# A change to a kernel

A Trainium2 kernel in Tile. Each change is traced through the code before it is run; then its result is given, and at the end why.

## The inputs

The reference program's inputs, by name, type and shape:

~~~text
x: float32 [6250, 512]
src: int32 [100000]
dst: int32 [100000]
L0_gnn_W_self1: float32 [512, 512]
L0_gnn_W_neigh1: float32 [512, 512]
L0_gnn_b1: float32 [512]
L0_gnn_W_self2: float32 [512, 512]
L0_gnn_W_neigh2: float32 [512, 512]
L0_gnn_b2: float32 [512]
L0_ffn_Wg: float32 [512, 8]
L0_ffn_W1: float32 [8, 512, 512]
L0_ffn_b1: float32 [8, 512]
L0_ffn_W2: float32 [8, 512, 512]
L0_ffn_b2: float32 [8, 512]
L0_ffn_gamma: float32 [8, 512]
L0_ffn_beta: float32 [8, 512]
~~~

## The kernel

This version passes the check below. Parts that the changes do not touch are left out, as marked.

~~~python
from contextlib import ExitStack
from math import ceil, floor, sqrt
import concourse.bass as bass
import concourse.tile as tile
from concourse import mybir
from concourse._compat import with_exitstack
from concourse.masks import make_identity
F32 = mybir.dt.float32
I32 = mybir.dt.int32
U32 = mybir.dt.uint32
BF16 = mybir.dt.bfloat16
AF = mybir.ActivationFunctionType
OP = mybir.AluOpType
AX = mybir.AxisListType
PSUM = bass.MemoryType.PSUM
DRAM = bass.MemoryType.DRAM
P = 128
# ... lines 18 to 24 left out
def bcast(ap, n):
    return bass.AP(tensor=ap.tensor, offset=ap.offset, ap=[[0, P], [1, n]])
# ... lines 27 to 34 left out
def gnn_moe(ctx, tc, x, src, dst, Ws1, Wn1, gb1, Ws2, Wn2, gb2, Wg, W1, b1, W2, b2, gamma, beta, out):
    nc = tc.nc
    N, D = x.shape
    E = src.shape[0]
    NE = Wg.shape[1]
    C = D // P
    H = W1.shape[2]
    HC = H // P
    KD = C * H
    NB = (N + P - 1) // P
    rows = [min(P, N - b * P) for b in range(NB)]
    NT_E = (E + P - 1) // P
    NCH = (NT_E + TS - 1) // TS
# ... lines 48 to 51 left out
    dram = ctx.enter_context(tc.tile_pool(name="dram", bufs=1, space=DRAM))
# ... lines 53 to 57 left out
    consts = ctx.enter_context(tc.tile_pool(name="consts", bufs=1, side="left"))
    ident = consts.tile([P, P], F32, name="ident")
    make_identity(nc, ident)
    def iota(shape, name, pattern, base=0, mult=0):
        t = consts.tile(shape, F32, name=name)
        nc.gpsimd.iota(t, pattern=pattern, base=base, channel_multiplier=mult,
# ... lines 64 to 66 left out
    iota_p = iota([P, 1], "iota_p", [[0, 1]], mult=1)
    ones = consts.tile([P, P], F32, name="ones")
    nc.vector.memset(ones, 1.0)
# ... lines 70 to 75 left out
    eps = consts.tile([P, 1], F32, name="eps")
    nc.vector.memset(eps, EPS)
    deg = consts.tile([P, NB], F32, name="deg")
    rcnt = consts.tile([P, NB], F32, name="rcnt")
# ... lines 80 to 100 left out
    def turn_edges(raw, pps, dT, name, k0, m, t):
# ... lines 102 to 104 left out
        nc.tensor.transpose(pd[:, :m], f[:m], ident[:m, :m])
        return lambda: nc.vector.tensor_copy((dT if name == "d" else srcT)[:, k0 : k0 + m], pd[:, :m])
    def edge_tables(prep, pps, dT):
        if NCH * TS > NT_E:
            nc.vector.memset(dT[:, NT_E:], -1.0)
        pb = pps.tile([P, NCH], F32, name="pd")
        nc.tensor.matmul(pb, ones[0:1, :], dT.rearrange("p (c j) -> p j c", j=TS)[0:1, 0], start=True, stop=True)
        at = prep.tile([P, NCH], F32, name="at")
        nc.vector.tensor_copy(at, pb)
        nc.vector.tensor_tensor(
            rel[:, : NCH * TS].rearrange("p (c j) -> p c j", j=TS), dT.rearrange("p (c j) -> p c j", j=TS),
            at.rearrange("p (c o) -> p c o", o=1).to_broadcast([P, NCH, TS]), OP.subtract)
# ... lines 117 to 121 left out
    def edges_for_loops(prep):
        left = NT_E * P - E
        if left:
            for to, filler in ((dpad, -1), (spad, 0)):
                pad = prep.tile([1, P], I32, name=f"pad{-filler}")
                nc.gpsimd.memset(pad, filler)
                nc.gpsimd.dma_start(to[E:].rearrange("(o e) -> o e", o=1), pad[:, :left])
        nc.gpsimd.dma_start(dpad[:E], dst)
        nc.gpsimd.dma_start(spad[:E], src)
    def norm_stats(pool, t, n):
        st = pool.tile([P, 6], F32, name="st")
        nc.vector.bn_stats(st[:n], t)
        mv = pool.tile([P, 2], F32, name="mv")
        nc.vector.bn_aggr(mv[:n], st[:n])
        rs = pool.tile([P, 1], F32, name="rs")
        nc.scalar.activation(rs[:n], mv[:n, 1:2], AF.Sqrt, bias=eps[:n], scale=1.0)
        nc.vector.reciprocal(rs[:n], rs[:n])
        return mv, rs
    def transposed(pool, psp, t, func, n=P, out=None, bufs=2):
        pt = psp.tile([P, C, P], F32, name="pt")
        for c in range(C):
            nc.tensor.transpose(pt[:, c, :n], t[:n, c * P : (c + 1) * P], ident[:n, :n])
        tT = pool.tile([P, C, P], F32, name="tT", bufs=bufs) if out is None else out
        nc.scalar.activation(tT[:, :, :n], pt[:, :, :n], func)
        return tT
    def sums(z, pool, pap, room, pn, finish, ring, nring, each=None):
# ... lines 148 to 155 left out
        def gather(i):
            if i < nslot:
                for t in tiles[i]:
                    gathered[t] = ring()
                    nc.gpsimd.indirect_dma_start(
                        out=gathered[t], out_offset=None, in_=z[:, :],
                        in_offset=bass.IndirectOffsetOnAxis(ap=srcT[:, t : t + 1], axis=0))
        def build(i):
# ... lines 164 to 173 left out
            if pn is not None and j:
# ... lines 175 to 179 left out
        def add(i):
            g, j = divmod(i, TS)
            if pa[0] is None:
                pa[0] = pap.tile([P, D], F32, name="pa", bufs=2)
            for q, t in enumerate(tiles[i]):
                nc.tensor.matmul(pa[0][q * SW : (q + 1) * SW], hots[i][:, q], gathered.pop(t), start=(j == 0),
                                 stop=(j == TS - 1 or t == NT_E - 1), tile_position=(0, q * SW))
        def close(i):
            g = i // TS
            k = len(tiles[i]) * SW
            st = pool.tile([P, D], F32, name="st_", bufs=most)
            nc.scalar.copy(st[:k], pa[0][:k])
            strips[g] = st, k
            pa[0] = None
            if pn is not None:
# ... lines 195 to 198 left out
            for b in range(NB):
                if reach[b][1] == g:
                    at(i + 1, "mid", lambda b=b: prepare(b))
                    at(i + 1, "post", lambda b=b: take_out(i + 1, b))
        def prepare(b):
            for g in range(reach[b][0], reach[b][1] + 1):
# ... lines 205 to 208 left out
                if pn is not None:
                    sels_h[b, g] = pool.tile([P, P], BF16, name="sel_h", bufs=most)
                    nc.vector.tensor_copy(sels_h[b, g][:k], sels[b, g][:k])
        def take_out(i, b):
            a, z = reach[b]
            ps = room()
            for g in range(a, z + 1):
                st, k = strips[g]
                sel = sels.pop((b, g))
                nc.tensor.matmul(ps, sel[:k], st[:k], start=(g == a), stop=(g == z))
                if pn is not None:
                    nc.tensor.matmul(pn[:, 1], sels_h.pop((b, g))[:k], counts[g][:k], start=(g == a), stop=(g == z))
            for behind, place, what in finish(b, ps) if pn is None else finish(b, ps, pn[:, 1]):
# ... lines 222 to 227 left out
        while i < nslot or any(k[0] >= i for k in due):
            gather(i + ahead)
            if each is not None:
# ... lines 231 to 235 left out
            for what in due.pop((i, "mid"), ()):
# ... lines 237 to 240 left out
            for what in due.pop((i, "post"), ()):
                what()
            i += 1
    big = consts.tile([P, NB * D], F32, name="big")
    w1 = big[:, : NE * KD]
    NW = NE * KD // D
    def part(i):
        return big[:, i * D : (i + 1) * D]
    b_ctx = ExitStack()
    lay = b_ctx.enter_context(tc.tile_pool(name="lay", bufs=1, side="left"))
    NS = 3 * NB // 4
    xnT = [part(b).rearrange("p (c n) -> p c n", c=C) for b in range(NB)]
    if rows[-1] < P:
# ... lines 254 to 258 left out
    def load_b(b, name):
        t = lay.tile([P, D], F32, name=name)
        nc.scalar.dma_start(t, bcast(b, D))
        return t
    with tc.tile_pool(name="l0", bufs=3, side="right") as pool, \
            tc.tile_pool(name="prep", bufs=1, side="right") as prep, \
            tc.tile_pool(name="l0p", bufs=2, space=PSUM) as psp:
        batch = []
        for lo, hi in ((NS, NB), (0, NS)):
            full = hi if rows[hi - 1] == P else hi - 1
            at = lo
            while at < full:
# ... lines 271 to 277 left out
        where, spread, turned, made = {}, {}, {}, []
        def load(i):
            if i < len(batch):
                b0, m = batch[i]
                n = rows[b0]
# ... lines 283 to 286 left out
        def stats(b):
            n = rows[b]
            st = pool.tile([P, 6], F32, name="st")
            nc.vector.bn_stats(st[:n], where[b][0][:n])
            mv = pool.tile([P, 2], F32, name="mv")
            nc.vector.bn_aggr(mv[:n], st[:n])
            rs = pool.tile([P, 1], F32, name="rs")
            nc.scalar.activation(rs[:n], mv[:n, 1:2], AF.Sqrt, bias=eps[:n], scale=1.0)
            spread[b] = mv, rs
        def norm(b):
            n = rows[b]
            mv, rs = spread.pop(b)
            xt, xns, t = where.pop(b)
            xn = xns[:, t]
            nc.vector.reciprocal(rs[:n], rs[:n])
            nc.vector.tensor_scalar(xn[:n], xt[:n], mv[:n, 0:1], rs[:n], op0=OP.subtract, op1=OP.mult)
# ... lines 303 to 307 left out
            for c in range(C):
                nc.tensor.transpose(turned[b][:, c, :n], xn[:n, c * P : (c + 1) * P], ident[:n, :n])
        def keep(b):
            n = rows[b]
            nc.scalar.activation(xnT[b][:, :, :n], turned.pop(b)[:, :, :n], AF.Copy)
        def own(b):
            ps = psp.tile([P, D], F32, name="pm", bufs=3)
            for c in range(C):
                nc.tensor.matmul(ps, xnT[b][:, c], ws1[:, c], start=(c == 0), stop=(c == C - 1))
            made.append((b, ps))
        def add_bias():
            b, ps = made.pop(0)
            nc.vector.tensor_add(part(b), ps, bb1)
# ... lines 321 to 328 left out
        NE1 = NB - NS
        when = [8 + j * (NB - 8) // NE1 for j in range(NE1)]
        with tc.manual_schedule(engines=HAND):
            for k in range(NB + 5):
                if k < NB:
# ... lines 334 to 343 left out
                if 0 <= k - 1 < NB:
                    norm(order[k - 1])
                if k >= 4 and raws:
                    nearly = turn_edges(prep, psp, dT, *raws.pop(0))
                if 0 <= k - 4 < NB:
                    keep(order[k - 4])
                if k in when:
                    own(order[when.index(k)])
            while made:
                add_bias()
    lay = b_ctx.enter_context(tc.tile_pool(name="lay2", bufs=1, side="left"))
# ... lines 355 to 357 left out
    h1T = dram.tile([NS, P, D], F32, name="h1T")
    with tc.tile_pool(name="s1", bufs=2, side="right") as pool, \
            tc.tile_pool(name="s1a", bufs=1, space=PSUM) as pap, \
            tc.tile_pool(name="s1p", bufs=2, space=PSUM) as psp:
        LATE = 4
        late = []
        def layer1(b, pa, pd):
            n = rows[b]
            r = slice(b * P, b * P + n)
            own = {}
            def project(ph, tT, w, start, stop):
                for c in range(C):
                    nc.tensor.matmul(ph, tT[:, c], w[:, c], start=(start and c == 0), stop=(stop and c == C - 1))
            def u0():
                ps = psp.tile([P, D], F32, name="pm")
                project(ps, xnT[b], ws1, True, True)
                nc.vector.tensor_add(part(b), ps, bb1)
            def u1():
                own["aT"] = transposed(pool, psp, own["a"], AF.Copy)
            def u2():
                ph = psp.tile([P, D], F32, name="pm")
                project(ph, own["aT"], wn1, True, True)
                own["h"] = pool.tile([P, D], F32, name="h")
                nc.vector.scalar_tensor_tensor(own["h"], ph, rcnt[:, b : b + 1], part(b), op0=OP.mult, op1=OP.add)
            def u3():
                own["hT"] = transposed(pool, psp, own["h"], AF.Relu, out=xnT[b] if b >= NB - LATE else None)
                if b < NS:
                    nc.sync.dma_start(h1T[b], own["hT"].rearrange("p c n -> p (c n)"))
            def u4():
                pz = psp.tile([P, D], F32, name="pm")
                project(pz, own["hT"], wn2, True, True)
                t = pool.tile([P, D], F32, name="z")
                nc.scalar.copy(t, pz)
                nc.sync.dma_start(z2[r], t[:n])
            def u5():
                ps = psp.tile([P, D], F32, name="pm")
                project(ps, own["hT"], ws2, True, True)
                t = pool.tile([P, D], F32, name="s")
                nc.vector.tensor_add(t, ps, bb2)
# ... lines 397 to 399 left out
            nc.vector.reciprocal(rcnt[:, b : b + 1], rcnt[:, b : b + 1])
            own["a"] = pool.tile([P, D], F32, name="a")
            nc.scalar.copy(own["a"], pa)
            e = (b - 5) // 4
            if b >= 5 and (b - 5) % 4 == 0 and e < NE:
                nc.sync.dma_start(w1[:, e * KD : (e + 1) * KD].rearrange("p (c h) -> p c h", c=C),
                                  W1[e].rearrange("(c p) h -> p c h", p=P))
            if b >= NB - LATE:
                late.append(u5)
            return ([(1, "post", u0)] if b < NS else []) + [
                (1, "mid", u1), (2, "mid", u2), (3, "mid", u3), (4, "mid", u4)
            ] + ([(5, "post", u5)] if NS <= b < NB - LATE else [])
        with tc.manual_schedule(engines=HAND):
            sums(xn_d, pool, pap, lambda: pap.tile([P, D], F32, name="ps"),
# ... lines 414 to 418 left out
    with tc.tile_pool(name="chk", bufs=1, side="right") as pool, \
            tc.tile_pool(name="chkp", bufs=1, space=PSUM) as psp:
# ... lines 421 to 423 left out
        nc.tensor.matmul(pt, total, ones[:, :NDEG], start=True, stop=True)
# ... lines 425 to 427 left out
    wp = ctx.enter_context(tc.tile_pool(name="wp", bufs=1, side="left"))
    wg = wp.tile([P, C, NE], F32, name="wg")
    nc.scalar.dma_start(wg, Wg.rearrange("(c p) e -> p c e", p=P))
    w2 = wp.tile([P, NE * KD], F32, name="w2")
    def load_w2(e):
        nc.sync.dma_start(w2[:, e * KD : (e + 1) * KD].rearrange("p (c d) -> p c d", c=HC),
                          W2[e].rearrange("(c p) d -> p c d", p=P))
    R = NB * P + P
    NT = (2 * N + NE * (P - 1)) // P
    NT0 = (2 * N + P - 1) // P
    SLOTS = NE * R + (NT - NT0) * P
    TAKE = [NB // 3, 27 * NB // 49, 38 * NB // 49]
    upto_n = [(2 * b * P - NE * (P - 1)) // P for b in TAKE]
    n0 = [0] + upto_n
# ... lines 442 to 447 stand in the diff
    accs = dram.tile([N, D], F32, name="accs")
    rt = ctx.enter_context(tc.tile_pool(name="rt", bufs=1, side="left"))
    slot = rt.tile([P, NB, 2], I32, name="slot")
    slotf = rt.tile([P, NB, 2], F32, name="slotf")
    wts = rt.tile([P, NB, 2], F32, name="wts")
    eqs = rt.tile([P, NB, 2, NE], BF16, name="eqs")
    off = rt.tile([1, NT], I32, name="off")
    eof = rt.tile([1, NT], I32, name="eof")
    fill = rt.tile([P, NE], F32, name="fill")
    first = rt.tile([P, NE], F32, name="first")
    gone = rt.tile([P, NE], F32, name="gone")
    closed = rt.tile([P, len(LEVEL), NE], F32, name="closed")
    shift = rt.tile([P, NTAKE, NE], F32, name="shift")
    bound = rt.tile([P, NTAKE, NE], F32, name="bound")
    b1T = rt.tile([P, NE * HC], F32, name="b1T")
    tri = rt.tile([P, P], BF16, name="tri")
    nc.vector.tensor_scalar(first, iota_row[:, :NE], float(R), None, op0=OP.mult)
    nc.vector.tensor_copy(fill, first)
    nc.vector.memset(gone, 0.0)
    nc.vector.tensor_scalar(tri, iota_row[:, :P], iota_p, None, op0=OP.is_gt)
    if rows[-1] < P:
        nc.vector.memset(eqs[:, NB - 1], 0.0)
        nc.vector.memset(slotf[:, NB - 1], 0.0)
# ... lines 471 to 491 stand in the diff
        nc.vector.tensor_scalar(hi, lo, -3.0, None, op0=OP.is_gt)
        nc.vector.tensor_scalar(lo, lo, 0.0, None, op0=OP.is_le)
        nc.vector.tensor_mul(pick_e, lo, hi)
    def free_of(inst, group, keep=()):
        tc.declare_no_dep(inst.ins, group=group, reason="distinct rows", keep=keep)
        tc.add_to_no_dep_group(group, inst.ins)
    tick = rt.tile([1, 1], F32, name="tick")
    def apart():
        nc.gpsimd.memset(tick, 0.0)
    def choose(pool, lg, n, eq):
        top = pool.tile([P, 8], F32, name="top")
        nc.vector.max(top[:n], lg[:n])
# ... lines 504 to 507 left out
        for k in range(2):
            nc.vector.tensor_scalar(eq[:n, k], iota_row[:n, :NE], tf[:n, k : k + 1], None, op0=OP.is_equal)
# ... lines 510 to 513 left out
    def weights(d, n, w):
        nc.vector.tensor_scalar(d[:n, 0:1], d[:n, 1:2], 1.0, None, op0=OP.add)
        nc.vector.reciprocal(w[:n, 0:1], d[:n, 0:1])
        nc.vector.tensor_mul(w[:n, 1:2], d[:n, 1:2], w[:n, 0:1])
    def gates_of(pool, eq, w, n):
        g2 = pool.tile([P, 2, NE], F32, name="g2")
        for k in range(2):
            nc.vector.tensor_scalar(g2[:n, k], eq[:n, k], w[:n, k : k + 1], None, op0=OP.mult)
        gates = pool.tile([P, NE], F32, name="gates")
        nc.vector.tensor_add(gates[:n], g2[:n, 0], g2[:n, 1])
        return gates
# ... lines 525 to 534 left out
    def take_up(pool, c, on, table):
        last = c == len(TAKE)
        k = (NT if last else n0[c + 1]) - n0[c]
        cnt = tiles_of(pool, "cnt", P - 1 if last else 0)
        ends = [gone] + ([closed[:, l] for l in range(len(LEVEL))] if last else []) + [cnt]
# ... lines 540 to 542 left out
        before = pool.tile([P, m + 1], F32, name="before")
        on.memset(before[:, 0:1], 0.0)
        base = pool.tile([P, m + 1], F32, name="base")
        for l, (at, lo, hi) in enumerate(lists):
# ... lines 547 to 551 left out
            on.tensor_scalar(base[:, s], base[:, s], float(P), None, op0=OP.mult)
            on.tensor_add(base[:, s], base[:, s], first)
            on.tensor_scalar(shift[:, at], base[:, s], -1.0, float(n0[c] * P), op0=OP.mult, op1=OP.add)
# ... lines 555 to 564 left out
        on.tensor_tensor(
            ge, iota_row[0:1, :k].rearrange("p (o k) -> p o k", o=1).to_broadcast([1, ne, k]),
            before[0:1, :ne].rearrange("p (e o) -> p e o", o=1).to_broadcast([1, ne, k]), OP.subtract)
        on.tensor_scalar(ge, ge, 0.0, None, op0=OP.is_ge)
        ef = pool.tile([1, k], F32, name="ef")
        def total(v):
            g = table("gev", ne, k)
            on.tensor_tensor(
                g, ge, v[0:1, :ne].rearrange("p (e o) -> p e o", o=1).to_broadcast([1, ne, k]), OP.mult)
            if on is nc.vector:
# ... lines 575 to 577 left out
            while h > 1:
# ... lines 579 to 585 left out
        on.tensor_scalar(pos, iota_row[0:1, :k], float(P), None, op0=OP.mult)
        on.tensor_add(pos, pos, ef)
        on.tensor_copy(off[:, n0[c] : n0[c] + k], pos)
        def to_bound(at, n):
            on.tensor_scalar(bound[:, at], n, float(P), None, op0=OP.mult)
            on.tensor_add(bound[:, at], bound[:, at], first)
        if last:
            for l in range(len(LEVEL)):
                to_bound(c + l, closed[:, l])
            return
        left = pool.tile([P, NE], F32, name="left")
        on.tensor_scalar(left, before[:, :NE], -1.0, float(k), op0=OP.mult, op1=OP.add)
        on.tensor_tensor(left, left, have, OP.min)
        on.tensor_scalar(left, left, 0.0, None, op0=OP.max)
        on.tensor_add(gone, gone, left)
        to_bound(c, gone)
    def places(room, yrow):
        m = NB * 2
        on = nc.gpsimd
        eq = eqs.rearrange("p b k e -> p (b k) e")
        sf = slotf.rearrange("p b k -> p (b k)")
        def of(v, f):
            t = room[:, : m * NE].rearrange("p (s e) -> p s e", e=NE)
            on.tensor_tensor(t, eq, v.rearrange("p (o e) -> p o e", o=1).to_broadcast([P, m, NE]), OP.mult)
            h = NE
            while h > 2:
# ... lines 612 to 632 left out
    class Up:
        def __init__(self, i, pool, psp, keep=True):
            self.i, self.pool, self.psp, self.keep = i, pool, psp, keep
        def fetch(self):
            insts, o = read(off, self.i, [ENG.SP], SLOTS - P)
            self.xg = self.pool.tile([P, D], F32, name="xg")
            inst = nc.sync.dma_start(self.xg, xs[bass.ds(o, P), :])
            tc.add_to_no_dep_group("xs", inst.ins)
        def turn_x(self):
            self.xT = transposed(self.pool, self.psp, self.xg, AF.Copy,
                                 out=self.pool.tile([P, C, P], F32, name="xgT", bufs=1))
        def times(self):
            _, self.e = read(eof, self.i, [ENG.PE, ENG.DVE], NE - 1)
            ph = self.psp.tile([P, D], F32, name="ph")
            for c in range(C):
                nc.tensor.matmul(ph, self.xT[:, c], w1[:, bass.ds(self.e * KD + c * D, D)],
                                 start=(c == 0), stop=(c == C - 1))
            self.h = self.pool.tile([P, H], F32, name="h", bufs=1)
            nc.scalar.copy(self.h, ph)
        def turn_h(self):
            pt = self.psp.tile([P, HC, P], F32, name="pt")
            for c in range(HC):
                nc.tensor.transpose(pt[:, c], self.h[:, c * P : (c + 1) * P], ident)
            hT = self.pool.tile([P, HC, P], F32, name="hT", bufs=1)
            for c in range(HC):
                nc.vector.tensor_scalar(hT[:, c], pt[:, c], b1T[:, bass.ds(self.e * HC + c, 1)], 0.0,
                                        op0=OP.add, op1=OP.max)
# ... lines 660 to 665 stand in the diff
        b1r = pool.tile([NE * HC, P], F32, name="b1r")
        nc.sync.dma_start(b1r, b1.rearrange("e (c p) -> (e c) p", p=P))
        pt = psp.tile([P, NE * HC], F32, name="pt")
        nc.tensor.transpose(pt, b1r, ident[: NE * HC, : NE * HC])
        nc.vector.tensor_copy(b1T, pt)
    with tc.tile_pool(name="s2", bufs=2, side="right") as pool, \
            tc.tile_pool(name="take", bufs=1, side="right") as taking, \
            tc.tile_pool(name="s2a", bufs=1, space=PSUM) as pap, \
            tc.tile_pool(name="s2p", bufs=2, space=PSUM) as psp:
        own = {}
        ready = {}
        at_slot = [0]
        nring = [0]
        ws2 = w2[:, 16 * D : 20 * D].rearrange("p (c d) -> p c d", c=C)
        nc.scalar.dma_start(ws2, Ws2.rearrange("(c p) f -> p c f", p=P))
        bb2 = w2[:, 20 * D : 21 * D]
        nc.scalar.dma_start(bb2, bcast(gb2, D))
        shares = {}
        def fetch_h1(q):
            if q < NS:
                shares[q] = w2[:, (21 + q % 3) * D : (22 + q % 3) * D]
                nc.sync.dma_start(shares[q], h1T[q])
        def share_of(q):
            hT = shares.pop(q).rearrange("p (c n) -> p c n", c=C)
            ps = psp.tile([P, D], F32, name="ph")
            for c in range(C):
                nc.tensor.matmul(ps, hT[:, c], ws2[:, c], start=(c == 0), stop=(c == C - 1))
            t = w2[:, (24 + q % 2) * D : (25 + q % 2) * D]
            nc.vector.tensor_add(t, ps, bb2)
            nc.sync.dma_start(s2[q * P : (q + 1) * P], t)
# ... lines 696 to 710 stand in the diff
                own[b] = xa, sa
        def route(b, pa):
            n = rows[b]
            r = slice(b * P, b * P + n)
            acc, a = own.pop(b)
            eq = eqs[:, b]
            t = {}
            def turn():
# ... lines 719 to 731 stand in the diff
                d = choose(pool, lg, n, eq)
                t["m"] = pool.tile([P, NE], BF16, name="m")
                nc.vector.tensor_add(t["m"][:n], eq[:n, 0], eq[:n, 1])
# ... lines 735 to 741 stand in the diff
                nc.vector.tensor_add(rk[:n], pr[:n, 0], fill[:n])
                nc.vector.tensor_add(fill, pr[:, 1], fill)
                if b + 1 in LEVEL:
                    nc.vector.tensor_copy(closed[:, LEVEL.index(b + 1)], tiles_of(pool, "now", P - 1))
                gk = pool.tile([P, 2, NE], F32, name="gk")
                for k in range(2):
# ... lines 748 to 764 stand in the diff
                    out=xs[:, :], out_offset=bass.IndirectOffsetOnAxis(ap=slot[:n, b, k : k + 1], axis=0),
                    in_=t["xn"][:n], in_offset=None)
                free_of(inst, "xs")
            def take():
                take_up(taking, TAKE.index(b + 1), nc.vector,
                        lambda name, ne, k: taking.tile([1, ne, k], F32, name=name))
# ... lines 771 to 791 stand in the diff
            c = max(c for c in range(len(n0)) if n0[c] <= j)
# ... lines 793 to 812 stand in the diff
                0:1, at + 4 * D * (name == "gev") : at + 4 * D * (name == "gev") + ne * k
            ].rearrange("p (e k) -> p e k", e=ne))
            zero = part(NW + 16)
            nc.gpsimd.memset(zero, 0.0)
            ends = last.tile([P, NE], I32, name="ends")
            nc.gpsimd.tensor_scalar(ends, fill, iota_p, None, op0=OP.add)
            for i in range(NT - NT0):
                free_of(nc.sync.dma_start(xs[NE * R + i * P : NE * R + (i + 1) * P, :], zero), "xs")
            for e in range(NE):
                apart()
                free_of(nc.gpsimd.indirect_dma_start(
                    out=xs[:, :], out_offset=bass.IndirectOffsetOnAxis(ap=ends[:, e : e + 1], axis=0),
                    in_=zero, in_offset=None), "xs")
        coming = []
        nspare = [0]
        def bring(b):
            n = rows[b]
            acc = io.tile([P, D], F32, name="acc", bufs=4)
            nc.sync.dma_start(acc[:n], accs[b * P : b * P + n])
            ready = [m for m, l in zip(NCL, LEVEL) if b < l] + [NT]
            yks = []
            for k in range(2):
                yk = part(NW + NE + nspare[0] % 8)
                nspare[0] += 1
                nc.gpsimd.indirect_dma_start(
                    out=yk[:n], out_offset=None, in_=ys[: ready[0] * P, :],
                    in_offset=bass.IndirectOffsetOnAxis(ap=yrow[:n, b, k : k + 1], axis=0))
                yks.append(yk)
            coming.append((b, acc, yks))
        def combine():
            b, acc, yks = coming.pop(0)
            n = rows[b]
            for k in range(2):
                nc.vector.scalar_tensor_tensor(acc[:n], yks[k][:n], wts[:n, b, k : k + 1], acc[:n],
                                               op0=OP.mult, op1=OP.add)
            nc.sync.dma_start(out[b * P : b * P + n], acc[:n])
        def pinned(tile, i, engines, most):
            insts, v = read(tile, i, engines, most)
            for inst in insts:
                tc.keep_in_program_order(inst)
            return v
        def fetch(i):
            if i >= up_next[0]:
                u = Up(i, io, ep, keep=False)
                o = pinned(off, i, [ENG.SP], SLOTS - P)
                u.xg = io.tile([P, D], F32, name="xg")
                nc.sync.dma_start(u.xg, xs[bass.ds(o, P), :])
                return u
            hT = io.tile([P, HC, P], F32, name="hT", bufs=3)
            nc.sync.dma_start(hT.rearrange("p c n -> p (c n)"), hd[i])
            return hT
        def turn_x(u):
            if isinstance(u, Up):
                u.e = pinned(eof, u.i, [ENG.PE, ENG.DVE], NE - 1)
                u.turn_x()
        def up(u):
            if isinstance(u, Up):
                ph = ep.tile([P, D], F32, name="ph")
                for c in range(C):
                    nc.tensor.matmul(ph, u.xT[:, c], w1[:, bass.ds(u.e * KD + c * D, D)],
                                     start=(c == 0), stop=(c == C - 1))
                u.h = io.tile([P, H], F32, name="h")
                nc.scalar.copy(u.h, ph)
        def turn_h(i, u):
            if isinstance(u, Up):
                pt = ep.tile([P, HC, P], F32, name="pt")
                for c in range(HC):
                    nc.tensor.transpose(pt[:, c], u.h[:, c * P : (c + 1) * P], ident)
                hT = io.tile([P, HC, P], F32, name="hT", bufs=3)
                for c in range(HC):
                    nc.vector.tensor_scalar(hT[:, c], pt[:, c], b1T[:, bass.ds(u.e * HC + c, 1)], 0.0,
                                            op0=OP.add, op1=OP.max)
# ... lines 885 to 939 stand in the diff
                for _ in range(min(3, NB - brought)):
                    bring(brought)
                    brought += 1
                combine()
    bp_ctx.close()
    def slow_path(pool, psp):
        WA = D + NDEG
        agg = dram.tile([N + P, WA], F32, name="agg")
        h1 = dram.tile([N, D], F32, name="h1")
        low = pool.tile([P, P], F32, name="low")
        nc.vector.tensor_scalar(low, iota_row[:, :P], iota_p, None, op0=OP.is_lt)
        spare = pool.tile([P, 1], F32, name="spare")
        nc.vector.tensor_scalar(spare, iota_p, float(N), None, op0=OP.add)
        zero = pool.tile([P, WA], F32, name="zero")
        def add_edges(z, t):
            ids = []
            for pad_d, name in ((dpad, "di"), (spad, "si")):
                i = pool.tile([P, 1], I32, name=name)
                nc.sync.dma_start(i, pad_d[bass.ds(t * P, P)].rearrange("(p o) -> p o", o=1))
                ids.append(i)
            row = pool.tile([P, D], F32, name="row")
            nc.gpsimd.indirect_dma_start(
                out=row, out_offset=None, in_=z[:, :],
                in_offset=bass.IndirectOffsetOnAxis(ap=ids[1][:, 0:1], axis=0))
# ... lines 964 to 966 left out
            nc.vector.tensor_scalar(wide, ones, d, None, op0=OP.mult)
            pd = psp.tile([P, P], F32, name="pt")
            nc.tensor.transpose(pd, wide, ident)
# ... lines 970 to 983 left out
            nc.tensor.matmul(pa, same, row, start=True, stop=True)
            pn = psp.tile([P, NDEG], F32, name="pl")
            nc.tensor.matmul(pn, same, ones[:, :NDEG], start=True, stop=True)
            now = pool.tile([P, WA], F32, name="now")
            nc.gpsimd.indirect_dma_start(
                out=now, out_offset=None, in_=agg[:, :],
                in_offset=bass.IndirectOffsetOnAxis(ap=at[:, 0:1], axis=0))
            nc.vector.tensor_add(now[:, :D], now[:, :D], pa)
            nc.vector.tensor_add(now[:, D:], now[:, D:], pn)
            nc.gpsimd.indirect_dma_start(
                out=agg[:, :], out_offset=bass.IndirectOffsetOnAxis(ap=at[:, 0:1], axis=0),
                in_=now, in_offset=None)
        def turn(t, func, name):
            pt = psp.tile([P, C, P], F32, name="pt")
            for c in range(C):
                nc.tensor.transpose(pt[:, c], t[:, c * P : (c + 1) * P], ident)
# ... lines 1000 to 1008 left out
        def spread(name, ap):
            t = pool.tile([P, D], F32, name=name)
            nc.sync.dma_start(t, bcast(ap, D))
            return t
        def layer(own, wn, ws, bb, b, n, last):
            r = bass.ds(b * P, n)
# ... lines 1015 to 1017 left out
            nc.vector.reciprocal(c1, c1)
            nc.vector.tensor_scalar(a[:, :D], a[:, :D], c1, None, op0=OP.mult)
            aT = turn(a, AF.Copy, "aT")
            oT = turn(load_rows("row", own, r, n), AF.Copy, "oT")
# ... lines 1022 to 1031 left out
            acc = load_rows("acc", x, r, n)
            nc.vector.tensor_add(acc, acc, h)
            mv, rs = norm_stats(pool, acc, P)
            nc.vector.tensor_scalar(h, acc, mv[:, 0:1], rs, op0=OP.subtract, op1=OP.mult)
            xT = turn(h, AF.Copy, "oT")
            eq = pool.tile([P, 2, NE], F32, name="eq")
            w = pool.tile([P, 2], F32, name="w")
            pl = psp.tile([P, NE], F32, name="pl")
            for c in range(C):
                nc.tensor.matmul(pl, xT[:, c], wg[:, c, :], start=(c == 0), stop=(c == C - 1))
            lg = pool.tile([P, NE], F32, name="lg")
            nc.vector.tensor_copy(lg, pl)
            weights(choose(pool, lg, P, eq), P, w)
            gates = gates_of(pool, eq, w, P)
            for e in range(NE):
                y = h
                for lT, we, bias, func in ((xT, w1, b1, AF.Relu), (None, w2, b2, None)):
                    pm = psp.tile([P, D], F32, name="pm")
                    for c in range(C):
                        nc.tensor.matmul(pm, (lT if lT is not None else hT)[:, c],
                                         we[:, e * KD + c * D : e * KD + (c + 1) * D],
                                         start=(c == 0), stop=(c == C - 1))
                    nc.vector.tensor_add(y, pm, spread("bb", bias[e]))
                    if func is not None:
                        hT = turn(y, func, "aT")
                mv, rs = norm_stats(pool, y, P)
                nc.vector.tensor_scalar(y, y, mv[:, 0:1], rs, op0=OP.subtract, op1=OP.mult)
                nc.vector.tensor_mul(y, y, spread("bb", gamma[e]))
                nc.vector.tensor_add(y, y, spread("bb", beta[e]))
                nc.vector.scalar_tensor_tensor(acc, y, gates[:, e : e + 1], acc, op0=OP.mult, op1=OP.add)
            nc.sync.dma_start(out[r], acc[:n])
        for z, wn_d, ws_d, b_d, last in ((xn_d, Wn1, Ws1, gb1, False), (h1, Wn2, Ws2, gb2, True)):
            nc.vector.memset(zero, 0.0)
            for b in range(NB):
                nc.sync.dma_start(agg[b * P : (b + 1) * P, :], zero)
            nc.sync.dma_start(agg[NB * P :, :], zero[: N + P - NB * P])
# ... lines 1068 to 1073 left out
            bb = spread("bbl", b_d)
# ... lines 1075 to 1079 left out
    with tc.tile_pool(name="slow", bufs=1, side="right") as pool, \
            tc.tile_pool(name="slow_p", bufs=1, space=PSUM) as psp:
# ... lines 1082 to 1102 left out
~~~

## The check

Each version is built for the chip and then run in the instruction-level simulator with its race detector on. The run must end, and the outputs must be finite and agree with the reference within bounds. A version can fail by a data race, a semaphore race, a deadlock, NaN or inf, wrong values, a read of memory that it has not written, or a refusal by the build. The simulator fills memory that was never written with NaN and refuses most reads of bytes that still belong to an earlier tile. Tile gives a tile its slot at its first write; tiles of one tag take their slots in the order in which the code first writes them, while other ready work may be reordered; a deadlock over slots is found when the kernel is built. The race detector takes semaphore waits and drains, with what follows from them, as order. Queue order serves between TensorE's matmuls and transposes, except in the row-tile case below; on another engine it does not order a compute instruction's write after an earlier compute instruction's read, whatever the distance. It also counts as data races, when nothing orders them, two engines on one PSUM bank and 32-partition quadrant, reads included; two matmuls from different row tiles of one tiling mode into one bank and quadrant; and two Pool instructions in which different Q7 cores both read or both write the same 16 partitions, the cores being counted from each operand's start partition. A wait on an engine's compute instruction covers its earlier compute instructions. Most reads of SBUF or PSUM bytes last written under another tensor's name are refused, padding included.

## Change 1, to the kernel above

~~~diff
--- before.py
+++ after.py
@@ -442,6 +442,7 @@
     LEVEL = [TAKE[-1], 42 * NB // 49, 46 * NB // 49]
     NTAKE = len(TAKE) + len(LEVEL) + 1
     NCL = [(2 * b * P + NE * (P - 1)) // P for b in LEVEL]
+    soon = [j for j in range(upto_n[-1]) if j % 2]
     xs = dram.tile([SLOTS, D], F32, name="xs")
     hd = dram.tile([upto_n[-1], P, D], F32, name="hd")
     ys = dram.tile([NT * P, D], F32, name="ys")
@@ -471,21 +472,23 @@
     NP3 = 3 * NE
     bp_ctx = ExitStack()
     bp = bp_ctx.enter_context(tc.tile_pool(name="bp", bufs=1, side="left"))
-    b2p_d = dram.tile([NE, 3, D], BF16, name="b2p_d")
-    b2p = bp.tile([NP3, D], BF16, name="b2p")
     pick_e = bp.tile([NP3, NE], F32, name="pick_e")
+    thirds = {}
     with tc.tile_pool(name="b2s", bufs=1, side="right") as pool:
-        left = pool.tile([NE, D], F32, name="left")
-        nc.scalar.dma_start(left, b2)
-        for k in range(3):
-            h = pool.tile([NE, D], BF16, name="h", bufs=3)
-            nc.vector.tensor_copy(h, left)
-            nc.scalar.dma_start(b2p_d[:, k], h)
-            if k < 2:
-                f = pool.tile([NE, D], F32, name="f")
-                nc.vector.tensor_copy(f, h)
-                nc.vector.tensor_sub(left, left, f)
-        nc.scalar.dma_start(b2p, b2p_d.rearrange("e k d -> (e k) d"))
+        for name, ap in (("b2", b2), ("gamma", gamma), ("beta", beta)):
+            thirds[name] = bp.tile([NP3, D], BF16, name=f"{name}_3")
+            to = dram.tile([NE, 3, D], BF16, name=f"{name}_d")
+            left = pool.tile([NE, D], F32, name="left", bufs=2)
+            nc.scalar.dma_start(left, ap)
+            for k in range(3):
+                h = pool.tile([NE, D], BF16, name="h", bufs=3)
+                nc.vector.tensor_copy(h, left)
+                nc.scalar.dma_start(to[:, k], h)
+                if k < 2:
+                    f = pool.tile([NE, D], F32, name="f")
+                    nc.vector.tensor_copy(f, h)
+                    nc.vector.tensor_sub(left, left, f)
+            nc.scalar.dma_start(thirds[name], to.rearrange("e k d -> (e k) d"))
         lo = pool.tile([NP3, NE], F32, name="lo")
         nc.vector.tensor_scalar(lo, iota_row[:NP3, :NE], 3.0, iota_p[:NP3], op0=OP.mult, op1=OP.subtract)
         hi = pool.tile([NP3, NE], F32, name="hi")
@@ -660,6 +663,41 @@
             self.hT = hT
             if self.keep:
                 nc.sync.dma_start(hd[self.i], hT.rearrange("p c n -> p (c n)"))
+    class Down:
+        def __init__(self, i, hT, e, pool, psp, y=None):
+            self.i, self.hT, self.e, self.pool, self.psp, self.y = i, hT, e, pool, psp, y
+            self.its = pool.tile([NP3, P], BF16, name="its", bufs=2)
+            nc.vector.tensor_scalar(self.its, ones[:NP3], pick_e[:, bass.ds(e, 1)], None, op0=OP.mult)
+        def row(self, name, to=None):
+            ps = self.psp.tile([P, D], F32, name=self.rows[name], bufs=1 + (self.rows[name] == "ph")) if to is None else to
+            nc.tensor.matmul(ps, self.its, thirds[name], start=to is None, stop=True)
+            return ps
+        def times(self):
+            self.py = self.psp.tile([P, D], F32, name="py", bufs=1 + (self.rows["beta"] == "pb"))
+            for c in range(HC):
+                nc.tensor.matmul(self.py, self.hT[:, c], w2[:, bass.ds(self.e * KD + c * D, D)],
+                                 start=(c == 0), stop=False)
+            self.row("b2", self.py)
+        def spread(self):
+            st = self.pool.tile([P, 6], F32, name="st")
+            nc.vector.bn_stats(st, self.py)
+            self.mv = self.pool.tile([P, 2], F32, name="mv")
+            nc.vector.bn_aggr(self.mv, st)
+            self.rs = self.pool.tile([P, 1], F32, name="rs")
+            nc.scalar.activation(self.rs, self.mv[:, 1:2], AF.Sqrt, bias=eps, scale=1.0)
+        def scale(self):
+            nc.vector.reciprocal(self.rs, self.rs)
+            nm = self.pool.tile([P, 1], F32, name="nm")
+            nc.vector.tensor_scalar(nm, self.mv[:, 0:1], self.rs, -1.0, op0=OP.mult, op1=OP.mult)
+            if self.y is None:
+                self.y = self.pool.tile([P, D], F32, name="y")
+            nc.scalar.activation(self.y, self.py, AF.Identity, bias=nm, scale=self.rs)
+        def affine(self):
+            self.g, self.b = self.row("gamma"), self.row("beta")
+        def finish(self):
+            nc.vector.tensor_mul(self.y, self.y, self.g)
+            nc.vector.tensor_add(self.y, self.y, self.b)
+            nc.sync.dma_start(ys[self.i * P : (self.i + 1) * P, :], self.y)
     up_next = [0]
     with tc.tile_pool(name="b1t", bufs=1, side="right") as pool, \
             tc.tile_pool(name="b1p", bufs=1, space=PSUM) as psp:
@@ -696,15 +734,13 @@
             fetch_h1(q + 3)
             if q == 0:
                 fetch_own(0)
-        bet = part(NW + 16)[:NE]
-        nc.sync.dma_start(bet, beta)
         def ring():
             nring[0] += 1
             return part(NW + (nring[0] - 1) % 12)
         def fetch_own(b):
             if b < NB:
                 n = rows[b]
-                xa = pool.tile([P, D], F32, name="xa", bufs=3)
+                xa = pool.tile([P, D], F32, name="xa")
                 nc.sync.dma_start(xa[:n], x[b * P : b * P + n])
                 sa = part(NW + 12)
                 nc.sync.dma_start(sa[:n], s2[b * P : b * P + n])
@@ -719,13 +755,13 @@
                 t["xT"] = transposed(pool, psp, t["xn"], AF.Copy, n=n,
                                      out=part(NW + 15).rearrange("p (c n) -> p c n", c=C))
             def logits():
-                pl = psp.tile([NE, P], F32, name="small")
+                pl = psp.tile([NE, P], F32, name="small", bufs=1)
                 for c in range(C):
                     nc.tensor.matmul(pl[:, :n], wg[:, c, :], t["xT"][:, c, :n], start=(c == 0), stop=(c == C - 1))
                 t["lT"] = pool.tile([NE, P], F32, name="lT", bufs=1)
                 nc.scalar.copy(t["lT"][:, :n], pl[:, :n])
             def experts():
-                pl = psp.tile([P, NE], F32, name="small")
+                pl = psp.tile([P, NE], F32, name="small", bufs=1)
                 nc.tensor.transpose(pl[:n], t["lT"][:, :n], ident[:NE, :NE])
                 lg = pool.tile([P, NE], F32, name="lg")
                 nc.vector.tensor_copy(lg[:n], pl[:n])
@@ -735,7 +771,7 @@
                 weights(d, n, wts[:, b])
             def rank():
                 m = t["m"]
-                pr = psp.tile([P, 2, NE], F32, name="small")
+                pr = psp.tile([P, 2, NE], F32, name="small", bufs=1)
                 nc.tensor.matmul(pr[:n, 0], tri[:n, :n], m[:n], start=True, stop=True)
                 nc.tensor.matmul(pr[:, 1], ones_h[:n, :], m[:n], start=True, stop=True)
                 rk = pool.tile([P, NE], F32, name="rk")
@@ -748,17 +784,6 @@
                     nc.vector.tensor_mul(gk[:n, k], eq[:n, k], rk[:n])
                 nc.vector.tensor_reduce(slotf[:n, b], gk[:n], AX.X, OP.add)
                 nc.vector.tensor_copy(slot[:n, b], slotf[:n, b])
-                t["gates"] = gates_of(pool, eq, wts[:, b], n)
-            def turn_gates():
-                pg = psp.tile([NE, P], F32, name="small")
-                nc.tensor.transpose(pg[:, :n], t["gates"][:n], ident[:n, :n])
-                t["gT"] = pool.tile([NE, P], F32, name="gT", bufs=1)
-                nc.scalar.copy(t["gT"][:, :n], pg[:, :n])
-            def share():
-                pb = psp.tile([P, D], F32, name="ph")
-                nc.tensor.matmul(pb[:n], t["gT"][:, :n], bet, start=True, stop=True)
-                nc.vector.tensor_add(acc[:n], acc[:n], pb[:n])
-                nc.sync.dma_start(accs[r], acc[:n])
             def send(k):
                 apart()
                 inst = nc.gpsimd.indirect_dma_start(
@@ -771,21 +796,24 @@
                 ready[TAKE.index(b + 1)] = at_slot[0] + 1
             nc.vector.scalar_tensor_tensor(a[:n], pa[:n], rcnt[:n, b : b + 1], a[:n], op0=OP.mult, op1=OP.add)
             nc.vector.scalar_tensor_tensor(acc[:n], a[:n], 0.0, acc[:n], op0=OP.max, op1=OP.add)
-            if b % 6 == 1 and b // 6 < NE:
-                load_w2(b // 6)
+            nc.sync.dma_start(accs[r], acc[:n])
+            for e in range(NE):
+                if b == (1 + 3 * e if e < NE // 2 else NB // 4 - 3 + e):
+                    load_w2(e)
             mv, rs = norm_stats(pool, acc[:n], n)
             t["xn"] = part(NW + 13 + b % 2)
             nc.vector.tensor_scalar(t["xn"][:n], acc[:n], mv[:n, 0:1], rs[:n], op0=OP.subtract, op1=OP.mult)
             fetch_own(b + 1)
-            todo = [(2, "mid", turn), (2, "post", logits), (3, "mid", experts), (4, "mid", rank),
-                    (5, "mid", lambda: send(0)), (5, "post", turn_gates), (6, "mid", lambda: send(1)), (6, "post", share)]
+            todo = [(2, "mid", turn), (3, "mid", logits), (4, "mid", experts), (5, "mid", rank),
+                    (6, "mid", lambda: send(0)), (7, "mid", lambda: send(1))]
             if b + 1 in TAKE:
                 todo.append((7, "post", take))
             return todo
         def each(i):
             at_slot[0] = i
-            if i == 1 or i % 2 == 0 and 0 < i < 2 * NS:
-                return [(0, "post", lambda: share_of(i // 2))]
+            q = i - 1 - i // 4
+            if i % 4 and q < NS:
+                return [(0, "post", lambda: share_of(q))]
             j = up_next[0]
             if i % 2 or j >= upto_n[-1]:
                 return []
@@ -793,20 +821,27 @@
             if ready.get(c, 1 << 30) > i:
                 return []
             up_next[0] += 1
-            u = Up(j, pool, psp)
+            u = Up(j, pool, psp, keep=j not in soon)
             u.fetch()
-            return [(3, "mid", u.turn_x), (3, "post", u.times), (4, "post", u.turn_h)]
+            todo = [(3, "mid", u.turn_x), (4, "mid", u.times), (5, "mid", u.turn_h)]
+            if j in soon:
+                d = {}
+                def begin():
+                    d[0] = Down(j, u.hT, u.e, pool, psp, part(NW + 16))
+                    d[0].rows = {"gamma": "ph", "beta": "ph"}
+                    d[0].times()
+                todo += [(6, "mid", begin), (7, "mid", lambda: d[0].spread()), (8, "mid", lambda: d[0].scale()),
+                         (8, "post", lambda: (d[0].affine(), d[0].finish()))]
+            return todo
         for q in range(3):
             fetch_h1(q)
         with tc.manual_schedule(engines=HAND):
             sums(z2, pool, pap, lambda: psp.tile([P, D], F32, name="ph"), None, route, ring, 12, each)
     g_ctx.close()
-    gmb = big[:, NW * D : NW * D + NE * D]
     with tc.tile_pool(name="io", bufs=2, side="right") as io, \
             tc.tile_pool(name="last", bufs=1, side="right") as last, \
             tc.tile_pool(name="ep", bufs=2, space=PSUM) as ep:
         yrow = last.tile([P, NB, 2], I32, name="yrow")
-        tc.keep_in_program_order(nc.scalar.dma_start(gmb, bcast(gamma, NE * D)))
         def list_rest():
             at = (NW + NE) * D
             take_up(last, len(TAKE), nc.gpsimd, lambda name, ne, k: big[
@@ -885,55 +920,40 @@
                 e = u.e
             else:
                 e, hT = pinned(eof, i, [ENG.PE, ENG.DVE], NE - 1), u
-            its = io.tile([NP3, P], BF16, name="its")
-            nc.vector.tensor_scalar(its, ones[:NP3], pick_e[:, bass.ds(e, 1)], None, op0=OP.mult)
-            return e, hT, its
-        def down(e, hT, its):
-            py = ep.tile([P, D], F32, name="py")
-            for c in range(HC):
-                nc.tensor.matmul(py, hT[:, c], w2[:, bass.ds(e * KD + c * D, D)],
-                                 start=(c == 0), stop=False)
-            nc.tensor.matmul(py, its, b2p, start=False, stop=True)
-            return e, py
-        def spread(py):
-            st = io.tile([P, 6], F32, name="st")
-            nc.vector.bn_stats(st, py)
-            mv = io.tile([P, 2], F32, name="mv")
-            nc.vector.bn_aggr(mv, st)
-            rs = io.tile([P, 1], F32, name="rs")
-            nc.scalar.activation(rs, mv[:, 1:2], AF.Sqrt, bias=eps, scale=1.0)
-            return mv, rs
-        def finish(i, e, py, mv, rs):
-            nc.vector.reciprocal(rs, rs)
-            y = io.tile([P, D], F32, name="y")
-            nc.vector.scalar_tensor_tensor(y, py, mv[:, 0:1], gmb[:, bass.ds(e * D, D)],
-                                           op0=OP.subtract, op1=OP.mult)
-            nc.scalar.activation(y, y, AF.Copy, scale=rs)
-            nc.sync.dma_start(ys[i * P : (i + 1) * P, :], y)
+            d = Down(i, hT, e, io, ep)
+            d.rows = {"gamma": "pg", "beta": "pb"}
+            return d
+        rest = [i for i in range(NT) if i not in soon]
+        NR = len(rest)
         state, prod = {}, {}
         brought = 0
         with tc.manual_schedule(engines=HAND):
-            for s in range(-4, NT + 1):
+            for s in range(-4, NR + 1):
                 if s - 1 in prod:
-                    mv, rs = spread(prod[s - 1][1])
-                if 0 <= s + 1 < NT:
+                    prod[s - 1].spread()
+                if 0 <= s + 1 < NR:
                     up(state[s + 1])
-                if 0 <= s < NT:
-                    state[s] = turn_h(s, state[s])
+                if 0 <= s < NR:
+                    state[s] = turn_h(rest[s], state[s])
                 if s - 1 in prod:
-                    finish(s - 1, *prod.pop(s - 1), mv, rs)
-                if 0 <= s + 2 < NT:
+                    prod[s - 1].scale()
+                    prod[s - 1].affine()
+                if 0 <= s + 2 < NR:
                     turn_x(state[s + 2])
-                if 0 <= s + 4 < NT:
-                    state[s + 4] = fetch(s + 4)
-                if 0 <= s < NT:
-                    prod[s] = down(*state.pop(s))
+                if 0 <= s + 4 < NR:
+                    state[s + 4] = fetch(rest[s + 4])
+                if 0 <= s < NR:
+                    prod[s] = state.pop(s)
+                    prod[s].times()
                 if s == 0:
                     list_rest()
                     places(big[:, (NW + NE) * D : (NW + 2 * NE) * D], yrow)
                 for _ in range(len(coming)):
                     combine()
-                while s > NCL[0] and brought < LEVEL[-1] * (s - NCL[0]) // (NT - 1 - NCL[0]) and brought < LEVEL[-1]:
+                if s - 1 in prod:
+                    prod.pop(s - 1).finish()
+                done = rest[min(s, NR - 1)] - NCL[0]
+                while done > 0 and brought < LEVEL[-1] * done // (NT - 1 - NCL[0]) and brought < LEVEL[-1]:
                     bring(brought)
                     brought += 1
             while brought < NB or coming:
~~~

### Trace

1. The hunks in order:
   - `soon`: odd tiles below `upto_n[-1]`.
   - `b2p` becomes `thirds` for b2, gamma and beta: three `bp` tiles, three DRAM tiles, `left` with two slots.
   - New class `Down`: tags `its`, `py`, `nm`, `y`, and rows in `ph` or `pg`/`pb`.
   - In `s2`: `bet` goes, `xa` drops to two slots, `small` to one bank.
   - `route`: beta share removed, `accs` stored at once, `load_w2` and callbacks moved.
   - `each`: shares on three slots of four, `Up` callbacks spread, `Down` for odd tiles with `part(NW + 16)`.
   - Last phase: `gmb` goes, the loop runs over `rest`, `finish` moves below `combine`.

2. PSUM banks. In `s2`, `pa` takes 2, `pt` 2, `ph` 2, `small` 1, and `py` 1 + ("ph" == "pb") = 1: eight. In `ep`, `ph` 2, `pt` 2, `py` 2, `pg` 1, `pb` 1: eight. The Trainium skill gives eight 2 KiB banks per partition, so both fit exactly.

3. Can `affine` deadlock in `s2`, taking two `ph` slots at once? Earlier holders are `room()`, `share_of` and `Up.times`. Each is followed in its own callback by its reader (`scalar_tensor_tensor`, `tensor_add(t, ps, bb2)`, `scalar.copy(self.h, ph)`). `affine` and `finish` are one callback, so no third `ph` comes between. `py` lives from +6 to +8; odd tiles start at least four slots apart, so the next `py` starts at +10. `small` is taken at 3, 4 and 5, each use read within its callback. No cycle arises.

4. Single-slot tiles of `Up`. For a start at slot i: `xgT` is written at i+3 and read at i+4, next written at i+5. `h` is written at i+4, read at i+5, next i+6. `hT` is written at i+5 and read by `begin` at i+6; the next writer is i+7. Does `u.e` survive to i+6, where the next tile's `times` reads its own? `begin` was put on the list at i, the other at i+2, so `begin` comes first, and it emits both the `pick_e` and `w2` uses there. It closes on list order.

5. Shares and `w2`. With NB = 49 as the fractions suggest, NS = 36. `q = i - 1 - i // 4`: i=1 gives 0, 2 gives 1, 3 gives 2, 5 gives 3, 23 gives 17, 47 gives 35. All are covered once. Does `load_w2(4)`, over `ws2` at 16D, precede a share? `b == NB // 4 - 3 + e` gives b = 13, 14, 15, 16. The constants TS and SW are left out. The passing code had its last share at i=70 and expert 4's load at b=25, which alone only bounds the spacing. The pacing of 68 even-slot tiles beginning after b=15 fits about four slots per block, putting b=13 after slot 55, beyond 47. The deciding constant is not printed.

6. `Down` and the late experts. The first odd tile begins after `take` at b=15 plus 7, plus at least two slots for j=1 and six to `begin`. At four slots per block, b=16 issues `load_w2(7)` before that. Tile sees the DMA write before the dynamic read of `w2`.

7. Routing buffers. `xn` has two parts; `send(1)` now reads at +7 mid. Block b+2 rewrites the part in its route. At four slots per block that is +8 post, after the read; only a distance of exactly six would newly break. `part(NW + 15)` is written at +2 and read at +3, with the next block four slots later. `xa` is now finished in `route`, before `fetch_own(b + 1)`, so two slots serve. `send(1)` at 7 mid still precedes `take` at 7 post, so the fetches see all the rows.

8. Are all `soon` tiles produced? `rest` never visits them. Each `each` that takes a tile adds callbacks up to +8, and `while i < nslot or any(k[0] >= i for k in due)` therefore keeps running past `nslot`, until `j >= upto_n[-1]`. The third class is ready after b=37, before the end. What guards the call of `each` beyond `if each is not None` is left out; nothing printed stops it.

9. Last phase, reads of `ys` and `hd`. Even tiles store `hd` (`keep=j not in soon`), and only those are loaded. With about N=6272, NT=105 and NCL=[83, 91, 99]. `rest[33]` is 66, `rest[34]` is 68, so the first new `Up` is fetched at s=30, after `list_rest` at s=0. At s the store of `rest[s-1]` is issued before `bring`. First `done > 0` means `rest[s]` = 84, so 83 is stored and rows below tile 83 exist. Block 38 comes at done=18: `rest[s]` = 101, 100 stored, 91 tiles needed. Block 42 at done=20: 102 stored, 99 needed. At s=NR, `min` clamps and everything is stored. No unwritten read results.

10. Arithmetic. `nm` = mean × rs × −1, then `AF.Identity` with scale rs and bias nm gives (py − mean)·rs. Gamma and beta rows come from one-hot `its` times three bf16 parts, with fresh start flags. Beta weighted in `combine` equals the removed gate share. `tensor_mul(y, y, g)` has one PSUM input, within the skill's limit.

11. `part(NW + 16)` as `y`: part 48 of `big`. The ring ends at 43 and `xn`/`xT` at 47, so from `s2` on only `zero` in `list_rest` shares it, written later under the same tensor with dependencies tracked. `yks` use 40 to 47. The old `bet` readers are gone.

12. Space. `bp` grows 2 KiB. In `s2` the lost `xa` slot gives 2 KiB back, and `gT` balances `its`. The `io` phase gains about 2 KiB; its total cannot be formed from the printed lines.

13. The riskiest new access is the early `load_w2(4)` over `ws2`, closed by shares ending at slot 47 if blocks come four slots apart. Next is `soon` tiles skipped by `rest`, closed by the `due` loop. No printed line leads to a failure; a pass is forecast, with residual doubt about the unseen slot constants.

Verdict before the run: it passes the check (chance of passing: 73 in 100).

### Result

The version read memory that it had not written, or went out of bounds.

~~~text
RuntimeError: Attempt to read data for sbuf tensor yrow_20279 (id: 3620) accessed memory that's potentially conflicting with
  - xa_19173 (line 743, id: 3452)
  - xa_19709 (line 743, id: 3535)
~~~

## Trying a fix

The message says that a read of `yrow` (id 3620) met bytes last written as `xa`, ids 3452 and 3535, both from line 743. `yrow` is filled by `places`, called only at `s == 0`, and read by the gathers in `bring`. The old guard `s > NCL[0]` kept `bring` away from the prologue. The changed line `done = rest[min(s, NR - 1)] - NCL[0]` runs from `s = -4`, and Python takes `rest[-4]` from the list's end. With step 9's sizes that is tile 101, so `done` is 18 and 46 * 18 // 21 = 39 blocks are brought in that first trip, before `places`. Step 9 recounted only the later slots. The repair must clamp the index below too, which restores the pacing at its source. The other `rest[...]` lookups are guarded by `0 <=` tests.

~~~diff
--- before.py
+++ after.py
@@ -953,5 +953,5 @@
                 if s - 1 in prod:
                     prod.pop(s - 1).finish()
-                done = rest[min(s, NR - 1)] - NCL[0]
+                done = rest[max(0, min(s, NR - 1))] - NCL[0]
                 while done > 0 and brought < LEVEL[-1] * done // (NT - 1 - NCL[0]) and brought < LEVEL[-1]:
                     bring(brought)
~~~

For negative `s` the index becomes 0, `rest[0]` is 0 and `done` is negative, so no `bring` precedes `places`. From `s = 0` on nothing differs: the first gather comes at tile 84, with at most three blocks a slot against four `acc` slots and eight `yk` parts. No space is added. The remaining risk is a fault that the early gathers hid, in the last phase's PSUM rows or in the unseen pacing of `load_w2`; it looks modest. Chance of passing: 85 in 100.

The patched version gave wrong values.

~~~text
output 0 (6250, 512): relative error 1.970e-01 (under 2e-2 is asked for); farthest at (3603, 497): 3.132122755050659 for -0.8564382195472717
~~~

### A second try, on top of the first

The read of `yrow` is gone; the wrong values are a second fault that it hid. Step 7 left it open: a distance of exactly six slots between blocks b and b+2. `t["xn"] = part(NW + 13 + b % 2)` gives both the same part. The route of b+2 runs "post" and rewrites it at +6, while the change moved `send(1)` of b to (7, "mid"), so its scatter puts b+2's rows at b's second places in `xs`. The passing code sent at (6, "mid"), just before. Blocks likely close so, as groups last a left-out TS slots; three fits the four-slot average and the old limit. The repair must emit both sends before +6 "post". Row 3603 lies in block 28, but the message names no buffer. A third part is not free: 44 to 48 are all in use.

~~~diff
--- before.py
+++ after.py
@@ -806,5 +806,5 @@
             fetch_own(b + 1)
             todo = [(2, "mid", turn), (3, "mid", logits), (4, "mid", experts), (5, "mid", rank),
-                    (6, "mid", lambda: send(0)), (7, "mid", lambda: send(1))]
+                    (5, "post", lambda: send(0)), (6, "mid", lambda: send(1))]
             if b + 1 in TAKE:
                 todo.append((7, "post", take))
~~~

`rank` writes `slot` at 5 "mid", `send(0)` follows at 5 "post" and `send(1)` at 6 "mid", so both reads of `xn` are emitted before b+2 may rewrite it, and Tile makes the rewrite wait. `take` at 7 "post" still follows. No tile or space is added. The doubt is whether TS brings blocks six slots apart at all; if not, the values are wrong for another reason, such as `load_w2(4)` reaching `ws2` before slot 47. Chance of passing: 84 in 100.

The patched version passed the check.

The pass confirms the clamp and the second patch together: it needed the earlier sends. TS is left out, so the printed lines alone do not show a spacing of exactly six, but the two runs point to it. At five or less the passing version's `send(1)` would still come too late, and at seven or more the failing version's would have come in time. The two patches together cure both faults, and were not run on a chip. `send(1)` regains its old place and `send(0)` comes just after `rank`'s slot work, so the change's later sends are given up.

## Why change 1 failed

By the check's rule, most reads of SBUF or PSUM bytes under one tile's name are refused while another tile wrote them last. The first version's `while s > NCL[0]` kept negative s away from `bring`.

The second fault has its own rule: Tile orders conflicting accesses in the order in which the code writes them, so a scatter written after a rewrite of its source sends the new rows, properly ordered and without a race. Before the change, (6, "mid") stood ahead of a route at +6 "post".

On a chip both orders would do harm: in the first, stale floats would serve as row numbers, and in the second, wrong rows would reach the experts. Neither was run there.

The trace in hindsight. Step 9 assumed s ≥ 0, although it places `list_rest` at s = 0 itself and the loop's printed start is -4. It checked only the upper clamp. Its "No unwritten read results" is therefore false. Its counts for non-negative s (39 at done 18, 43 at done 20, with 91 and 99 tiles needed) are right for its assumed sizes.

Step 7 named the second fault's condition, "only a distance of exactly six would newly break", and then set it aside with an average of four slots per block. Blocks close only at group ends, so an average does not bound the smallest distance; the trace needed a lower bound for it. The pass with the sends moved back bears this out, though TS stays unprinted.

Step 13 ranked `load_w2(4)` over `ws2` and the skipped `soon` tiles as the risks. Both stand unchanged in the patched version, so neither made it fail. Its "No printed line leads to a failure" is false, since the line that sets `done` is printed in the diff.

To carry over. When a guard on a loop counter is replaced by a list lookup with that counter, evaluate the first trips: in a loop that starts below zero, a Python index wraps to the list's end and can start consumers before their producer. When a reader of a rotated buffer is moved later, test it against the smallest distance to the next writer, not the average.
